# Per-bank and per-half splitting of the RMS-norm statistics and the output-projection residual, with a new PSUM bank for half the projection and a reordered early V and Q/K projection

A Trainium2 kernel in raw Bass, reviewed for correctness before it was run.

## The reference

~~~python
import numpy as np
import jax
import jax.numpy as jnp
def _softmax(x, axis=-1):
    return jax.nn.softmax(x, axis=axis)
def _gelu(x):
    return jax.nn.gelu(x, approximate=True)
def _silu(x):
    return jax.nn.silu(x)
def _sigmoid(x):
    return jax.nn.sigmoid(x)
def _layernorm(x, axis=-1, eps=1e-05):
    m = jnp.mean(x, axis=axis, keepdims=True)
    v = jnp.var(x, axis=axis, keepdims=True)
    return (x - m) / jnp.sqrt(v + eps)
def _scatter_add(tgt, idx, src, axis=0):
    return tgt.at[idx].add(src)
def _segment_sum(src, seg, n):
    return jax.ops.segment_sum(src, seg, n)
kernel_name = 'mk_seq_preln_d1_jaxref_r4_33fa9e'
def setup_inputs(seed: int=0):
    np.random.seed(seed)
    _w = jnp.asarray
    def _L0_attn_setup():
        import jax, jax.numpy as jnp
        import numpy as np
        NUM_HEADS = 4
        CHUNK = 64
        GATE_NORM = 16.0
        EPS = 1e-05
        def _xavier(key, fan_in, fan_out):
            gain = 2.0 ** (-2.5)
            limit = gain * np.sqrt(6.0 / (fan_in + fan_out))
            return jax.random.uniform(key, (fan_in, fan_out), jnp.float32, -limit, limit)
        def _to_chunks(t, B, H, NC, C):
            d = t.shape[-1]
            return t.reshape(B, H, NC, C, d).transpose(2, 0, 1, 3, 4)
        def _gla_forward(x, Wq, Wk, Wv, Wg, gk_w1, gk_w2, gk_b2, g_norm_w, Wo):
            B, L, D = x.shape
            H = NUM_HEADS
            C = CHUNK
            NC = L // C
            q = x @ Wq
            k = x @ Wk
            v = x @ Wv
            gk = jax.nn.log_sigmoid(x @ gk_w1 @ gk_w2 + gk_b2) / GATE_NORM
            def split_heads(t):
                return t.reshape(B, L, H, -1).transpose(0, 2, 1, 3)
            q, k, v, gk = map(split_heads, (q, k, v, gk))
            dk = q.shape[-1]
            scale = dk ** (-0.5)
            qc = _to_chunks(q, B, H, NC, C)
            kc = _to_chunks(k, B, H, NC, C)
            vc = _to_chunks(v, B, H, NC, C)
            gc = _to_chunks(gk, B, H, NC, C)
            Bcum = jnp.cumsum(gc, axis=3)
            causal = jnp.tril(jnp.ones((C, C), jnp.float32))
            def step(Hst, inp):
                qi, ki, vi, bi = inp
                qg = qi * jnp.exp(bi) * scale
                kg = ki * jnp.exp(-bi)
                o_inter = jnp.einsum('bhcd,bhde->bhce', qg, Hst)
                A = jnp.einsum('bhtd,bhsd->bhts', qg, kg) * causal
                o_intra = jnp.einsum('bhts,bhse->bhte', A, vi)
                b_last = bi[:, :, -1:, :]
                kH = ki * jnp.exp(b_last - bi)
                H_new = jnp.exp(b_last).transpose(0, 1, 3, 2) * Hst + jnp.einsum('bhcd,bhce->bhde', kH, vi)
                return (H_new, o_inter + o_intra)
            dv = v.shape[-1]
            H0 = jnp.zeros((B, H, dk, dv), jnp.float32)
            _, oc = jax.lax.scan(step, H0, (qc, kc, vc, Bcum))
            o = oc.transpose(1, 2, 0, 3, 4).reshape(B, H, L, dv)
            o = o.transpose(0, 2, 1, 3)
            rms = jnp.sqrt(jnp.mean(o * o, axis=-1, keepdims=True) + EPS)
            o_n = o / rms * g_norm_w
            g = (x @ Wg).reshape(B, L, H, dv)
            o = o_n * g * jax.nn.sigmoid(g)
            return o.reshape(B, L, H * dv) @ Wo
        key = jax.random.key(seed)
        ks = jax.random.split(key, 8)
        B, L, D = (4, 512, 256)
        Dk, Dv, R = (256, 512, 16)
        x = jax.random.normal(ks[0], (B, L, D), jnp.float32)
        return {'x': x, 'Wq': _xavier(ks[1], D, Dk), 'Wk': _xavier(ks[2], D, Dk), 'Wv': _xavier(ks[3], D, Dv), 'Wg': _xavier(ks[4], D, Dv), 'gk_w1': _xavier(ks[5], D, R), 'gk_w2': _xavier(ks[6], R, Dk), 'gk_b2': jnp.zeros((Dk,), jnp.float32), 'g_norm_w': jnp.ones((Dv // NUM_HEADS,), jnp.float32), 'Wo': _xavier(ks[7], Dv, D)}
    _L0_attn_in = _L0_attn_setup()
    def _L0_ffn_setup():
        import jax, jax.numpy as jnp
        import numpy as np
        D_MODEL, D_FF, RANK = (256, 1024, 64)
        B, S = (4, 1024)
        key = jax.random.key(seed)
        ks = jax.random.split(key, 7)
        return {'x': jax.random.normal(ks[0], (B, S, D_MODEL), dtype=jnp.float32), 'U1': jax.random.normal(ks[1], (D_MODEL, RANK), dtype=jnp.float32) * 0.02, 'V1': jax.random.normal(ks[2], (RANK, D_FF), dtype=jnp.float32) * 0.02, 'b1': jnp.zeros((D_FF,), dtype=jnp.float32), 'U2': jax.random.normal(ks[3], (D_FF, RANK), dtype=jnp.float32) * 0.02, 'V2': jax.random.normal(ks[4], (RANK, D_MODEL), dtype=jnp.float32) * 0.02, 'b2': jnp.zeros((D_MODEL,), dtype=jnp.float32)}
    _L0_ffn_in = _L0_ffn_setup()
    _d = {'L0_attn_x': _L0_attn_in['x'], 'L0_attn_Wq': _L0_attn_in['Wq'], 'L0_attn_Wk': _L0_attn_in['Wk'], 'L0_attn_Wv': _L0_attn_in['Wv'], 'L0_attn_Wg': _L0_attn_in['Wg'], 'L0_attn_gk_w1': _L0_attn_in['gk_w1'], 'L0_attn_gk_w2': _L0_attn_in['gk_w2'], 'L0_attn_gk_b2': _L0_attn_in['gk_b2'], 'L0_attn_g_norm_w': _L0_attn_in['g_norm_w'], 'L0_attn_Wo': _L0_attn_in['Wo'], 'L0_ffn_U1': _L0_ffn_in['U1'], 'L0_ffn_V1': _L0_ffn_in['V1'], 'L0_ffn_b1': _L0_ffn_in['b1'], 'L0_ffn_U2': _L0_ffn_in['U2'], 'L0_ffn_V2': _L0_ffn_in['V2'], 'L0_ffn_b2': _L0_ffn_in['b2']}
    _x0 = _d['L0_attn_x']
    _d['L0_attn_x'] = jax.random.normal(jax.random.fold_in(jax.random.key(seed), 1), (4, 1024, 256), dtype=_x0.dtype)
    del _x0
    return _d
def reference(L0_attn_x, L0_attn_Wq, L0_attn_Wk, L0_attn_Wv, L0_attn_Wg, L0_attn_gk_w1, L0_attn_gk_w2, L0_attn_gk_b2, L0_attn_g_norm_w, L0_attn_Wo, L0_ffn_U1, L0_ffn_V1, L0_ffn_b1, L0_ffn_U2, L0_ffn_V2, L0_ffn_b2):
    def _L0_attn_ref(x, Wq, Wk, Wv, Wg, gk_w1, gk_w2, gk_b2, g_norm_w, Wo):
        import jax, jax.numpy as jnp
        import numpy as np
        NUM_HEADS = 4
        CHUNK = 64
        GATE_NORM = 16.0
        EPS = 1e-05
        def _xavier(key, fan_in, fan_out):
            gain = 2.0 ** (-2.5)
            limit = gain * np.sqrt(6.0 / (fan_in + fan_out))
            return jax.random.uniform(key, (fan_in, fan_out), jnp.float32, -limit, limit)
        def _to_chunks(t, B, H, NC, C):
            d = t.shape[-1]
            return t.reshape(B, H, NC, C, d).transpose(2, 0, 1, 3, 4)
        def _gla_forward(x, Wq, Wk, Wv, Wg, gk_w1, gk_w2, gk_b2, g_norm_w, Wo):
            B, L, D = x.shape
            H = NUM_HEADS
            C = CHUNK
            NC = L // C
            q = x @ Wq
            k = x @ Wk
            v = x @ Wv
            gk = jax.nn.log_sigmoid(x @ gk_w1 @ gk_w2 + gk_b2) / GATE_NORM
            def split_heads(t):
                return t.reshape(B, L, H, -1).transpose(0, 2, 1, 3)
            q, k, v, gk = map(split_heads, (q, k, v, gk))
            dk = q.shape[-1]
            scale = dk ** (-0.5)
            qc = _to_chunks(q, B, H, NC, C)
            kc = _to_chunks(k, B, H, NC, C)
            vc = _to_chunks(v, B, H, NC, C)
            gc = _to_chunks(gk, B, H, NC, C)
            Bcum = jnp.cumsum(gc, axis=3)
            causal = jnp.tril(jnp.ones((C, C), jnp.float32))
            def step(Hst, inp):
                qi, ki, vi, bi = inp
                qg = qi * jnp.exp(bi) * scale
                kg = ki * jnp.exp(-bi)
                o_inter = jnp.einsum('bhcd,bhde->bhce', qg, Hst)
                A = jnp.einsum('bhtd,bhsd->bhts', qg, kg) * causal
                o_intra = jnp.einsum('bhts,bhse->bhte', A, vi)
                b_last = bi[:, :, -1:, :]
                kH = ki * jnp.exp(b_last - bi)
                H_new = jnp.exp(b_last).transpose(0, 1, 3, 2) * Hst + jnp.einsum('bhcd,bhce->bhde', kH, vi)
                return (H_new, o_inter + o_intra)
            dv = v.shape[-1]
            H0 = jnp.zeros((B, H, dk, dv), jnp.float32)
            _, oc = jax.lax.scan(step, H0, (qc, kc, vc, Bcum))
            o = oc.transpose(1, 2, 0, 3, 4).reshape(B, H, L, dv)
            o = o.transpose(0, 2, 1, 3)
            rms = jnp.sqrt(jnp.mean(o * o, axis=-1, keepdims=True) + EPS)
            o_n = o / rms * g_norm_w
            g = (x @ Wg).reshape(B, L, H, dv)
            o = o_n * g * jax.nn.sigmoid(g)
            return o.reshape(B, L, H * dv) @ Wo
        return _gla_forward(x, Wq, Wk, Wv, Wg, gk_w1, gk_w2, gk_b2, g_norm_w, Wo)
    def _L0_ffn_ref(x, U1, V1, b1, U2, V2, b2):
        import jax, jax.numpy as jnp
        import numpy as np
        D_MODEL, D_FF, RANK = (256, 1024, 64)
        B, S = (4, 1024)
        P = jnp.einsum('bsd,dr->bsr', x, U1)
        H = jax.nn.gelu(jnp.einsum('bsr,rf->bsf', P, V1) + b1)
        Q = jnp.einsum('bsf,fr->bsr', H, U2)
        return jnp.einsum('bsr,rd->bsd', Q, V2) + b2
    x = L0_attn_x
    x = x + _L0_attn_ref(_layernorm(x, axis=-1), L0_attn_Wq, L0_attn_Wk, L0_attn_Wv, L0_attn_Wg, L0_attn_gk_w1, L0_attn_gk_w2, L0_attn_gk_b2, L0_attn_g_norm_w, L0_attn_Wo)
    x = x + _L0_ffn_ref(_layernorm(x, axis=-1), L0_ffn_U1, L0_ffn_V1, L0_ffn_b1, L0_ffn_U2, L0_ffn_V2, L0_ffn_b2)
    return x
_drawn_inputs = setup_inputs
def setup_inputs(seed=0):
    import zlib
    import numpy as np
    out = dict(_drawn_inputs(seed))
    spreads = {'L0_attn_gk_b2': (0.0, 0.8),
     'L0_attn_g_norm_w': (1.0, 0.6),
     'L0_ffn_b1': (0.0, 0.8),
     'L0_ffn_b2': (0.0, 0.8)}
    factors = {'L0_attn_Wq': 3.814,
     'L0_attn_Wk': 3.784,
     'L0_attn_Wv': 3.803,
     'L0_attn_Wg': 3.805,
     'L0_attn_gk_w1': 8.0,
     'L0_attn_gk_w2': 8.0,
     'L0_attn_Wo': 3.799,
     'L0_ffn_U1': 8.0,
     'L0_ffn_V1': 8.0,
     'L0_ffn_U2': 8.0,
     'L0_ffn_V2': 8.0}
    for name, (base, spread) in spreads.items():
        noise = np.random.default_rng([zlib.crc32(name.encode()), seed]).standard_normal(out[name].shape)
        drawn = base * np.exp(spread * noise) if base else spread * noise
        out[name] = jnp.asarray(drawn.astype(out[name].dtype))
    for name, factor in factors.items():
        out[name] = (out[name] * factor).astype(out[name].dtype)
    return out
~~~

## The kernel before

This version passed the check below.

Parts that the change does not touch are left out, as marked.

~~~python
from contextlib import ExitStack
import concourse.bass as bass
from concourse import mybir
ALU = mybir.AluOpType
ACT = mybir.ActivationFunctionType
AX_X = mybir.AxisListType.X
F32 = mybir.dt.float32
F32R = mybir.dt.float32r
P = 128
ALL = slice(None)
CHUNK = 64
HEADS = 4
GATE_NORM = 16.0
EPS = 1e-5
def count_past(eng, sem, n):
    if not isinstance(n, int) or n > 0:
        eng.wait_ge(sem, n)
def build(nc, x, Wq, Wk, Wv, Wg, gk_w1, gk_w2, gk_b2, g_norm_w, Wo, U1, V1, b1, U2, V2, b2, out):
    B, L, D = x.shape
    DK = Wq.shape[1]
    DV = Wv.shape[1]
    R = gk_w1.shape[1]
    dk, dv = DK // HEADS, DV // HEADS
    RF, FF = V1.shape
    KC = D // P
    MC = DK // P
    FC = FF // P
    PAIRS = B // 2
    STEPS = PAIRS * L // P
    TOK = 2 * P
    SCALE = float(dk) ** -0.5
    assert (KC, MC, dv, dk, FC, PAIRS) == (2, 2, 128, 64, 8, 2)
    with ExitStack() as ctx:
        def sb(name, *shape):
            return ctx.enter_context(nc.sbuf_tensor(name, list(shape), F32))
        def sem(name):
            return ctx.enter_context(nc.semaphore(name))
        banks = [ctx.enter_context(nc.psum_tensor(f"bank{i}", [P, 512], F32)) for i in range(8)]
        def parts(name, *shape):
            return [ctx.enter_context(nc.sbuf_tensor(f"{name}_{x}", list(shape), F32R)) for x in ("hi", "lo")]
        wq, wk = sb("wq", P, KC, DK), sb("wk", P, KC, DK)
        wv, wg = sb("wv", P, KC, DV), sb("wg", P, KC, DV)
        w1, w2 = sb("w1", P, KC, 2, R), sb("w2", 4 * R, DK)
        wo = sb("wo", P, HEADS, D)
        u1, v1 = sb("u1", P, KC, 2, RF), sb("v1", P, FF)
        u2, v2 = sb("u2", P, FC, RF), sb("v2", P, D)
        wq_p, wk_p = parts("wq", P, KC, DK), parts("wk", P, KC, DK)
        wv_p, wg_p = parts("wv", P, KC, DV), parts("wg", P, KC, DV)
        wo_p, v1_p, u1_p = parts("wo", P, HEADS, D), parts("v1", P, FF), parts("u1", P, KC, 2 * RF)
        w2_p, v2_p = parts("w2", 4 * R, DK), parts("v2", P, D)
        w1_s = ctx.enter_context(nc.sbuf_tensor("w1_s", [P, KC, 2, 2, R], F32R))
        u2_s = ctx.enter_context(nc.sbuf_tensor("u2_s", [P, FC, 2, RF], F32R))
        gate_bias = sb("gate_bias", P, MC)
        norm_w = sb("norm_w", P, 1)
        ff_bias = sb("ff_bias", P, FC)
        out_bias = sb("out_bias", P, D)
        ident = sb("ident", P, P)
        causal = sb("causal", P, P)
        carry = sb("carry", P, MC * TOK)
        neg_half, eps, eps_sum = sb("neg_half", P, 8), sb("eps", P, 2), sb("eps_sum", P, 8)
        x_n = [sb(f"x_n{c}", P, 2, D) for c in range(2)]
        x_res = [sb(f"x_res{c}", P, 2, D) for c in range(2)]
        stats1, mv1, rstd1 = sb("stats1", P, 2, 6), sb("mv1", P, 2, 2), sb("rstd1", P, 2)
        var1 = sb("var1", P, 2)
        spare = sb("spare", P, 1)
        xn = sb("xn", P, 2, D)
        xnT = parts("xnT", P, KC, TOK)
        lowT = ctx.enter_context(nc.sbuf_tensor("lowT", [4 * R, TOK], F32R))
        absz, expz, log1 = sb("absz", P, MC, TOK), sb("expz", P, MC * TOK), sb("log1", P, MC * TOK)
        minz = sb("minz", P, MC, TOK)
        logsig, decay = sb("logsig", P, MC * TOK), sb("decay", P, MC * TOK)
        eb, enb = sb("eb", P, MC * TOK), sb("enb", P, MC * TOK)
        qg, kg = sb("qg", P, MC * TOK), sb("kg", P, MC * TOK)
        qs, kh = sb("qs", P, MC * TOK), sb("kh", P, MC * TOK)
        k0 = sb("k0", P, MC * 2, CHUNK)
        e01 = sb("e01", P, MC * 2)
        kht = sb("kht", P, 2, DK)
        vals = sb("vals", P, 2, DV)
        tanh_g, gate = sb("tanh_g", P, 2, DV), sb("gate", P, 2, DV)
        probs = sb("probs", P, 2, HEADS, P)
        state = [sb(f"state{c}", P, MC, 2, dv) for c in range(2)]
        sq, ssq = sb("sq", P, 2, HEADS * dv), sb("ssq", P, 2 * HEADS)
        meansq, rrms = sb("meansq", P, 2 * HEADS), sb("rrms", P, 2 * HEADS)
        y = sb("y", P, 2, DV)
        yT = parts("yT", P, 2, HEADS, P)
        x2 = [sb(f"x2_{c}", P, 2, D) for c in range(2)]
        x2b = sb("x2b", P, 2, D)
# ... lines 88 to 91 left out
        pT = ctx.enter_context(nc.sbuf_tensor("pT", [P, TOK], F32R))
# ... lines 93 to 102 left out
        def over_chunk(col):
            return col.to_broadcast([P, MC * 2, CHUNK])
        consts = sem("consts")
        wo_scaled = sem("wo_scaled")
        names = ("w1", "w2", "zb", "wv", "wq", "wk", "wg", "nw", "wo", "u1", "v1", "u2", "v2", "fb", "b2")
        in_of = {n: sem(f"in_{n}") for n in names}
        hi_of = {n: sem(f"hi_{n}") for n in ("w1", "w2", "wv", "wq", "wk", "wg", "wo", "u1", "v1", "u2", "v2")}
        split_of = {n: sem(f"split_{n}") for n in hi_of}
        x_in = [sem(f"x_in{c}") for c in range(2)]
# ... lines 112 to 116 left out
        z_ps, absz_done, expz_done, log1_done = map(sem, ("z_ps", "absz_done", "expz_done", "log1_done"))
        minz_done, logsig_done, decay_done = map(sem, ("minz_done", "logsig_done", "decay_done"))
        eb_done, enb_done = sem("eb_done"), sem("enb_done")
        v_ps, v_done = [sem(f"v_ps{j}") for j in range(2)], [sem(f"v_done{j}") for j in range(2)]
        q_ps, k_ps, qg_done, kg_done = map(sem, ("q_ps", "k_ps", "qg_done", "kg_done"))
        k0_done, kh_done, qs0_done, qs1_done, e01_done = map(
            sem, ("k0_done", "kh_done", "qs0_done", "qs1_done", "e01_done"))
        g_ps, tanh_done, gate_done = ([sem(f"{n}{j}") for j in range(2)] for n in ("g_ps", "tanh_done", "gate_done"))
        score_ps, probs_done = ([sem(f"{n}{j}") for j in range(2)] for n in ("score_ps", "probs_done"))
        kht_ps, kht_done = sem("kht_ps"), sem("kht_done")
        o_ps, sq_done, ssq_done, y_done = ([sem(f"{n}{j}") for j in range(2)] for n in ("o_ps", "sq_done", "ssq_done", "y_done"))
        state_ps, state_done = sem("state_ps"), sem("state_done")
        meansq_done, rrms_done = sem("meansq_done"), sem("rrms_done")
        yT_ps, yT_hi, yT_done = ([sem(f"{n}{j}") for j in range(2)] for n in ("yT_ps", "yT_hi", "yT_done"))
        proj_ps, x2_done, x2b_done = sem("proj_ps"), sem("x2_done"), sem("x2b_done")
        stats2_done, mv2_done, var2_done, rstd2_done, x2n_done = map(
            sem, ("stats2_done", "mv2_done", "var2_done", "rstd2_done", "x2n_done"))
        x2nT_ps, x2nT_hi, x2nT_done, pT_ps, pT_hi, pT_done = map(
            sem, ("x2nT_ps", "x2nT_hi", "x2nT_done", "pT_ps", "pT_hi", "pT_done"))
        h_ps, gelu_done, h_hi, h_lo = ([sem(f"{n}{b}") for b in range(4)] for n in ("h_ps", "gelu_done", "h_hi", "h_lo"))
        qT_ps, qT_hi, qT_done, ff_ps, res_done, stored = map(sem, ("qT_ps", "qT_hi", "qT_done", "ff_ps", "res_done", "stored"))
        x_dram = x.rearrange("(c j) (i p) d -> c i p j d", c=PAIRS, p=P)
        out_dram = out.rearrange("(c j) (i p) d -> c i p j d", c=PAIRS, p=P)
        def rows(w, n):
            return w.rearrange("(k p) n -> p k n", k=n)
        loads = [
            ("w1", w1[:, :, 0, :], rows(gk_w1, KC)), ("w1", w1[:, :, 1, :], rows(gk_w1, KC)),
            *(("w2", w2[r * R:(r + 1) * R, :], gk_w2) for r in range(4)),
            ("zb", gate_bias[:, :], gk_b2),
            ("wv", wv[:, :, :], rows(Wv, KC)), ("wq", wq[:, :, :], rows(Wq, KC)), ("wk", wk[:, :, :], rows(Wk, KC)),
            ("wg", wg[:, :, :], rows(Wg, KC)),
            ("nw", norm_w[:, :], g_norm_w.rearrange("(p a) -> p a", a=1)),
            ("wo", wo[:, :, :], rows(Wo, HEADS)),
            ("u1", u1[:, :, 0, :], rows(U1, KC)), ("u1", u1[:, :, 1, :], rows(U1, KC)),
            ("v1", v1[0:RF, :], V1), ("v1", v1[RF:P, :], V1),
            ("u2", u2[:, :, :], rows(U2, FC)),
# ... lines 153 to 183 left out
        N_CONSTS = 11
        def on(step):
            return not isinstance(step, int) or 0 <= step < STEPS
        def has_past(step):
            return not isinstance(step, int) or step >= PAIRS
        def has_future(step):
            return not isinstance(step, int) or step < STEPS - PAIRS
        def dve_takes_lo(step, b):
            return isinstance(step, int) and step >= STEPS - 2 and b % 2 == 1
        def v_order(step):
            return (0, 1) if isinstance(step, int) and step == 0 else (1, 0)
        def run(eng, slot, before=None):
            for t in range(-2, 2):
# ... lines 197 to 205 left out
        @block.sync
        def _(sp):
            def before(t):
                for name, dst, src in {-1: loads[:5], 0: loads[5:]}.get(t, ()):
                    sp.dma_start(dst, src).then_inc(in_of[name], 16)
            def load_x(s, i, c):
                count_past(sp, xn_done, s - 1)
                sp.dma_start(x_n[c][:, :, :], x_dram[c, i]).then_inc(x_in[c], 16)
            def slot(t, i, c):
                if on(t + 2):
                    load_x(t + 2, i + 1, c)
                if on(t):
                    count_past(sp, x2_done, t - 1)
                    sp.dma_start(x_res[c][:, :, :], x_dram[c, i]).then_inc(xres_in[c], 16)
                if on(t - 1):
                    j = i - 1 + c
                    sp.wait_ge(res_done, t)
                    sp.dma_start(out_dram[1 - c, j], res[:, :, :]).then_inc(stored, 16)
            run(sp, slot, before)
            sp.wait_ge(stored, 16 * STEPS)
        @block.gpsimd
        def _(pool):
            pool.memset(neg_half[:, :], -0.5).then_inc(consts, 1)
            pool.memset(eps[:, :], EPS).then_inc(consts, 1)
            pool.memset(eps_sum[:, :], EPS * dv).then_inc(consts, 1)
            pool.memset(ident[:, :], 0.0).then_inc(consts, 1)
            pool.memset(causal[:, :], 1.0).then_inc(consts, 1)
# ... lines 233 to 236 left out
                               base=0, pattern=[[1, P]], channel_multiplier=-1).then_inc(consts, 1)
            def before(t):
                for name in {-1: ("w1", "w2"), 0: ("wo",), 1: ("u1", "v1", "u2", "v2")}.get(t, ()):
                    weight_lo(pool, name)
            def slot(t, i, c):
                a, p, f, n = t, t + 1, t - 1, t + 2
                if on(n):
                    pool.wait_ge(mv1_done, n + 1)
                    pool.tensor_tensor(var1[:, :], mv1[:, :, 1], eps[:, 0:2], ALU.add).then_inc(var1_done, 1)
                    pool.wait_ge(var1_done, n + 1)
                    pool.tensor_tensor(rstd1[:, :], var1[:, :], neg_half[:, 0:2], ALU.pow).then_inc(rstd1_done, 1)
                if on(a):
                    for j in range(2):
                        pool.wait_ge(ssq_done[j], a + 1)
                    pool.tensor_tensor(meansq[:, :], ssq[:, :], eps_sum[:, :], ALU.add).then_inc(meansq_done, 1)
                    pool.wait_ge(meansq_done, a + 1)
                    pool.tensor_tensor(rrms[:, :], meansq[:, :], neg_half[:, :], ALU.pow).then_inc(rrms_done, 1)
                if on(f):
                    for b in range(4):
                        if not dve_takes_lo(f, b):
                            h_lo_part(pool, f, b)
                if on(p):
                    if isinstance(p, int) and p == 0:
                        weight_lo(pool, "wk")
                        weight_lo(pool, "wg")
                    if has_future(p):
                        pool.wait_ge(eb_done, p + 1)
                        count_past(pool, state_done, p)
                        pool.tensor_tensor(e01[:, :], ebc[:, :, 0, last], ebc[:, :, 1, last], ALU.mult).then_inc(e01_done, 1)
                    pool.wait_ge(qg_done, p + 1)
                    pool.tensor_tensor(qsc[:, :, 1, :], qgc[:, :, 1, :], over_chunk(ebc[:, :, 0, last:]), ALU.mult).then_inc(qs1_done, 1)
                    pool.wait_ge(kg_done, p + 1)
                    pool.tensor_tensor(k0[:, :, :], kgc[:, :, 0, :], over_chunk(ebc[:, :, 0, last:]), ALU.mult).then_inc(k0_done, 1)
                    if has_future(p):
                        pool.tensor_tensor(khc[:, :, 1, :], kgc[:, :, 1, :], over_chunk(ebc[:, :, 1, last:]), ALU.mult)
                        pool.wait_ge(k0_done, p + 1)
                        pool.tensor_tensor(khc[:, :, 0, :], k0[:, :, :], over_chunk(ebc[:, :, 1, last:]), ALU.mult).then_inc(kh_done, 1)
                if on(a):
                    pool.wait_ge(mv2_done, a + 1)
                    pool.tensor_tensor(var2[:, :], mv2[:, :, 1], eps[:, 0:2], ALU.add).then_inc(var2_done, 1)
                    pool.wait_ge(var2_done, a + 1)
                    pool.tensor_tensor(rstd2[:, :], var2[:, :], neg_half[:, 0:2], ALU.pow).then_inc(rstd2_done, 1)
                    count_past(pool, res_done, a)
                    if isinstance(a, int) and a == 0:
                        arrived(pool, "b2")
                    pool.tensor_tensor(x2b[:, :, :], x2[c][:, :, :], out_bias[:, :].unsqueeze(1).to_broadcast([P, 2, D]), ALU.add).then_inc(x2b_done, 1)
            run(pool, slot, before)
        @block.scalar
        def _(act):
# ... lines 286 to 288 left out
            def slot(t, i, c):
                a, p, f = t, t + 1, t - 1
                if on(p):
                    act.wait_ge(xnT_ps, p + 1)
                    act.activation(xnT[0][:, :, :].rearrange("p k s -> p (k s)"), banks[5][:, :], ACT.Copy).then_inc(xnT_hi, 1)
                    if isinstance(p, int) and p == 0:
                        for name in ("wv", "wq", "wk"):
# ... lines 296 to 316 left out
                if on(a):
                    for j in range(2):
                        act.wait_ge(o_ps[j], a + 1)
                        for h in range(HEADS):
                            e = slice(h * dv, (h + 1) * dv)
                            sq_sum = act.activation(sq[:, j, e], banks[j][:, e], ACT.Square, accum_out=ssq[:, j * HEADS + h:j * HEADS + h + 1])
                        sq_sum.then_inc(ssq_done[j], 1)
                if on(p):
                    act.wait_ge(decay_done, p + 1)
                    act.activation(eb[:, :], decay[:, :], ACT.Exp, scale=1.0 / GATE_NORM).then_inc(eb_done, 1)
                    act.activation(enb[:, :], decay[:, :], ACT.Exp, scale=-1.0 / GATE_NORM).then_inc(enb_done, 1)
                if on(f):
                    if isinstance(f, int) and f == 0:
                        arrived(act, "fb")
                    for b in range(4):
                        act.wait_ge(h_ps[b], f + 1)
                        for k in range(2):
                            fc = 2 * b + k
                            g = act.activation(hT[:, fc, :], banks[4 + b][:, k * TOK:(k + 1) * TOK], ACT.Gelu_apprx_tanh, bias=ff_bias[:, fc:fc + 1])
                        g.then_inc(gelu_done[b], 1)
                if on(p):
                    for j in v_order(p):
                        act.wait_ge(v_ps[j], p + 1)
                        act.activation(vals[:, j, :], banks[2 + j][:, :], ACT.Copy).then_inc(v_done[j], 1)
                    if isinstance(p, int) and p == 0:
                        for name in ("wo", "u1", "v1"):
                            weight_hi(act, name)
                if on(a):
                    for j in range(2):
                        act.wait_ge(yT_ps[j], a + 1)
                        act.activation(yT[0][:, j, :, :].rearrange("p h s -> p (h s)"), banks[6 + j][:, :], ACT.Copy).then_inc(yT_hi[j], 1)
                if on(p):
                    for j in range(2):
# ... lines 350 to 353 left out
        def _(dve):
# ... lines 355 to 360 left out
            def slot(t, i, c):
                a, p, f, n = t, t + 1, t - 1, t + 2
                if on(p):
                    dve.wait_ge(xnT_hi, p + 1)
                    dve.tensor_tensor(xnT[1][:, :, :].rearrange("p k s -> p (k s)"), banks[5][:, :],
                                      xnT[0][:, :, :].rearrange("p k s -> p (k s)").bitcast(F32), ALU.subtract).then_inc(xnT_done, 1)
                if on(f):
                    dve.wait_ge(rstd2_done, f + 1)
# ... lines 369 to 371 left out
                if on(a):
                    for hh in range(2):
                        dve.wait_ge(score_ps[hh], a + 1)
                        dve.tensor_tensor(probs[:, hh, :, :], banks[hh][:, :].rearrange("p (g s) -> p g s", g=4),
                                          causal[:, :].unsqueeze(1).to_broadcast([P, 4, P]), ALU.mult).then_inc(probs_done[hh], 1)
                if on(p):
                    dve.wait_ge(low_ps, p + 1)
# ... lines 379 to 397 left out
                if on(p):
                    if isinstance(p, int) and p == 0:
                        weight_lo(dve, "wq")
                    dve.wait_ge(absz_done, p + 1)
                    for m in range(MC):
                        mz = dve.tensor_scalar(minz[:, m, :], banks[3][:, m * TOK:(m + 1) * TOK], gate_bias[:, m:m + 1], 0.0, ALU.add, ALU.min)
                    mz.then_inc(minz_done, 1)
                if on(f):
                    dve.wait_ge(pT_ps, f + 1)
# ... lines 407 to 409 left out
                if on(p):
                    dve.wait_ge(log1_done, p + 1)
                    dve.wait_ge(minz_done, p + 1)
                    dve.tensor_tensor(logsig[:, :], minz[:, :, :].rearrange("p m s -> p (m s)"), log1[:, :], ALU.subtract).then_inc(logsig_done, 1)
                    dve.wait_ge(logsig_done, p + 1)
                    dve.tensor_tensor_scan(decay[:, :], carry[:, :], logsig[:, :], 0.0, ALU.mult, ALU.add).then_inc(decay_done, 1)
                if on(a) and has_future(a):
                    dve.wait_ge(state_ps, a + 1)
                    dve.wait_ge(e01_done, a + 1)
                    for m in range(MC):
                        for j in range(2):
                            g = m * 2 + j
                            st = dve.scalar_tensor_tensor(out=state[c][:, m, j, :], in0=state[c][:, m, j, :], scalar=e01[:, g:g + 1],
                                                          in1=banks[2][:, g * dv:(g + 1) * dv], op0=ALU.mult, op1=ALU.add)
                    st.then_inc(state_done, 1)
                if on(a):
                    dve.wait_ge(rrms_done, a + 1)
                    for hh in range(2):
                        for g in range(4):
                            m, j = g // 2, g % 2
                            h = 2 * m + hh
                            yj = dve.scalar_tensor_tensor(out=y[:, j, h * dv:(h + 1) * dv], in0=banks[hh][:, g * dv:(g + 1) * dv],
                                                          scalar=rrms[:, hh * 4 + g:hh * 4 + g + 1],
                                                          in1=gate[:, j, h * dv:(h + 1) * dv], op0=ALU.mult, op1=ALU.mult)
                        yj.then_inc(y_done[hh], 1)
                if on(f):
                    for b in range(2):
                        fc = slice(2 * b, 2 * b + 2)
                        dve.wait_ge(gelu_done[b], f + 1)
                        dve.tensor_copy(hT_p[0][:, fc, :], hT[:, fc, :]).then_inc(h_hi[b], 1)
                        if dve_takes_lo(f, b):
                            h_lo_part(dve, f, b)
                if on(f):
                    for b in range(2, 4):
                        fc = slice(2 * b, 2 * b + 2)
                        dve.wait_ge(gelu_done[b], f + 1)
                        dve.tensor_copy(hT_p[0][:, fc, :], hT[:, fc, :]).then_inc(h_hi[b], 1)
                        if dve_takes_lo(f, b):
                            h_lo_part(dve, f, b)
                if on(n):
                    dve.wait_ge(rstd1_done, n + 1)
                    count_past(dve, xnT_ps, n)
                    for j in range(2):
                        xj = dve.tensor_scalar(xn[:, j, :], x_n[c][:, j, :], mv1[:, j, 0:1], rstd1[:, j:j + 1], ALU.subtract, ALU.mult)
                    xj.then_inc(xn_done, 1)
                if on(p):
                    if isinstance(p, int) and p == 0:
                        arrived(dve, "nw")
                        arrived(dve, "wo")
                        dve.tensor_scalar(wo[:, :, :], wo[:, :, :], norm_w[:, 0:1], 0.5 * float(dv) ** 0.5, ALU.mult, ALU.mult).then_inc(wo_scaled, 1)
                    dve.wait_ge(q_ps, p + 1)
                    dve.wait_ge(eb_done, p + 1)
                    dve.scalar_tensor_tensor(out=qg[:, :], in0=banks[4][:, :], scalar=SCALE, in1=eb[:, :], op0=ALU.mult, op1=ALU.mult).then_inc(qg_done, 1)
                    dve.wait_ge(k_ps, p + 1)
                    dve.wait_ge(enb_done, p + 1)
                    dve.tensor_tensor(kg[:, :], banks[5][:, :], enb[:, :], ALU.mult).then_inc(kg_done, 1)
                    dve.wait_ge(qg_done, p + 1)
                    dve.tensor_copy(qsc[:, :, 0, :], qgc[:, :, 0, :]).then_inc(qs0_done, 1)
                if on(a):
                    for j in range(2):
                        dve.wait_ge(yT_hi[j], a + 1)
                        dve.tensor_tensor(yT[1][:, j, :, :].rearrange("p h s -> p (h s)"), banks[6 + j][:, :],
                                          yT[0][:, j, :, :].rearrange("p h s -> p (h s)").bitcast(F32), ALU.subtract).then_inc(yT_done[j], 1)
                if on(p):
                    for j in range(2):
                        dve.wait_ge(tanh_done[j], p + 1)
                        dve.scalar_tensor_tensor(out=gate[:, j, :], in0=tanh_g[:, j, :], scalar=1.0, in1=banks[j][:, :],
                                                 op0=ALU.add, op1=ALU.mult).then_inc(gate_done[j], 1)
                if on(f):
                    dve.wait_ge(qT_ps, f + 1)
                    dve.tensor_copy(qT[0][:, :], banks[2][:, 0:TOK]).then_inc(qT_hi, 1)
                    dve.wait_ge(qT_hi, f + 1)
                    dve.tensor_tensor(qT[1][:, :], banks[2][:, 0:TOK], qT[0][:, :].bitcast(F32), ALU.subtract).then_inc(qT_done, 1)
                if on(a):
                    dve.wait_ge(proj_ps, a + 1)
                    dve.wait_ge(xres_in[c], 16 * (i + 1))
                    dve.tensor_tensor(x2[c][:, :, :].rearrange("p j d -> p (j d)"), banks[3][:, :],
                                      x_res[c][:, :, :].rearrange("p j d -> p (j d)"), ALU.add).then_inc(x2_done, 1)
                    dve.wait_ge(x2_done, a + 1)
                    for j in range(2):
                        st = dve.bn_stats(stats2[:, j, :], x2[c][:, j, :])
                    st.then_inc(stats2_done, 1)
                    dve.wait_ge(stats2_done, a + 1)
                    dve.tensor_copy(spare[:, :], stats2[:, 1, 0:1])
                    for j in range(2):
                        st = dve.bn_aggr(mv2[:, j, :], stats2[:, j, :])
                    st.then_inc(mv2_done, 1)
                if on(f):
                    dve.wait_ge(ff_ps, f + 1)
                    dve.wait_ge(x2b_done, f + 1)
                    count_past(dve, stored, 16 * f)
                    dve.tensor_tensor(res[:, :, :].rearrange("p j d -> p (j d)"), banks[4][:, :],
                                      x2b[:, :, :].rearrange("p j d -> p (j d)"), ALU.add).then_inc(res_done, 1)
            run(dve, slot)
        @block.tensor
        def _(pe):
            pe.wait_ge(consts, N_CONSTS)
            mm = nc.tensor.matmul
            def mm3(out, left, right, first=True, last=True):
                mm(out, left[0], right[0], start=first, stop=False)
                mm(out, left[0], right[1], start=False, stop=False)
                return mm(out, left[1], right[0], start=False, stop=last)
            def split(name, step):
                if isinstance(step, int) and step == 0:
                    pe.wait_ge(split_of[name], 1)
            def both(t, *at):
                return [x[at] for x in t]
            def slot(t, i, c):
# ... lines 518 to 525 left out
                if on(a):
# ... lines 527 to 531 left out
                    for g in range(4):
                        m, j = g // 2, g % 2
                        for hh in range(2):
                            r, at = slice(hh * dk, hh * dk + dk), g * P
                            mm(banks[hh][:, at:at + P], kgt[r, m, j, :], qgt[r, m, j, :], start=True, stop=True)
                    for g in range(4):
                        m, j = g // 2, g % 2
                        for hh in range(2):
                            r, at = slice(hh * dk, hh * dk + dk), g * P
                            s = mm(banks[hh][0:CHUNK, at + CHUNK:at + P], k0[r, g, :], qgt[r, m, j, CHUNK:], start=True, stop=True)
                            if g == 3:
                                s.then_inc(score_ps[hh], 1)
                if on(a) and has_future(a):
                    pe.wait_ge(kh_done, a + 1)
                    for j in range(2):
                        for m in range(MC):
                            s = nc.tensor.transpose(banks[2][:, j * DK + m * P:j * DK + (m + 1) * P], kht_in[:, m, j, :], ident[:, :])
                    s.then_inc(kht_ps, 1)
                if on(p):
                    pe.wait_ge(xnT_done, p + 1)
                    count_past(pe, yT_done[0], a)
                    split("w1", p)
                    for k in range(KC):
                        for x in range(2):
                            s = mm(banks[6][0:4 * R, 0:TOK], w1_s[:, k, :, :, :].rearrange("p b a r -> p (b a r)"), xnT[x][:, k, :],
                                   start=(k == x == 0), stop=(k == x == 1))
                    s.then_inc(low_ps, 1)
                if on(f):
                    pe.wait_ge(x2n_done, f + 1)
                    for k in range(KC):
                        for j in range(2):
                            s = nc.tensor.transpose(banks[3][:, k * TOK + j * P:k * TOK + (j + 1) * P], x2n[:, j, k * P:(k + 1) * P], ident[:, :])
                    s.then_inc(x2nT_ps, 1)
                if on(a):
                    pe.wait_ge(v_done[0], a + 1)
                    pe.wait_ge(v_done[1], a + 1)
                    for hh in range(2):
                        pe.wait_ge(probs_done[hh], a + 1)
                        for g in range(4):
                            m, j = g // 2, g % 2
                            h = 2 * m + hh
                            o = mm(banks[hh][:, g * dv:(g + 1) * dv], probs[:, hh, g, :], vals[:, j, h * dv:(h + 1) * dv],
                               start=(g == 0), stop=not has_past(a), skip_group_check=True)
                        if not has_past(a):
                            o.then_inc(o_ps[hh], 1)
                if on(p):
                    pe.wait_ge(low_done, p + 1)
# ... lines 579 to 592 left out
                if on(a) and has_past(a):
                    pe.wait_ge(qs0_done, a + 1)
                    pe.wait_ge(qs1_done, a + 1)
                    for g in range(4):
                        m, j = g // 2, g % 2
                        for hh in range(2):
                            r = slice(hh * dk, hh * dk + dk)
                            s = mm(banks[hh][:, g * dv:(g + 1) * dv], qst[r, m, j, :], state[c][r, m, j, :],
                                   start=False, stop=True, skip_group_check=True)
                            if g == 3:
                                s.then_inc(o_ps[hh], 1)
                if on(a) and has_future(a):
                    pe.wait_ge(kht_done, a + 1)
                    for m in range(MC):
                        for j in range(2):
                            for hh in range(2):
                                h = 2 * m + hh
                                s = mm(banks[2][hh * dk:(hh + 1) * dk, (m * 2 + j) * dv:(m * 2 + j + 1) * dv],
                                       kht[:, j, h * dk:(h + 1) * dk], vals[:, j, h * dv:(h + 1) * dv], start=True, stop=True)
                    s.then_inc(state_ps, 1)
                if on(f):
                    pe.wait_ge(pT_done, f + 1)
                    split("v1", f)
                    for b in range(4):
                        if b == 3:
                            count_past(pe, yT_done[1], a)
                        for k in range(2):
                            fc = 2 * b + k
                            for x in range(2):
                                s = mm(banks[4 + b][:, k * TOK:(k + 1) * TOK], v1_p[x][:, fc * P:(fc + 1) * P], pT[:, :], start=(x == 0), stop=(x == 1))
                        s.then_inc(h_ps[b], 1)
                if on(p):
                    split("wv", p)
                    for j in v_order(p):
                        if j == 0:
                            if has_future(a):
                                count_past(pe, state_done, a + 1)
                        else:
                            pe.wait_ge(minz_done, p + 1)
                        for k in range(KC):
                            s = mm3(banks[2 + j][:, :], both(xnT, ALL, k, slice(j * P, j * P + P)), both(wv_p, ALL, k), k == 0, k == KC - 1)
                        s.then_inc(v_ps[j], 1)
                    for b, w, done in ((0, wq_p, q_ps), (1, wk_p, k_ps)):
                        split("wq" if b == 0 else "wk", p)
                        if on(f):
                            pe.wait_ge(gelu_done[b], f + 1)
                        for m in range(MC):
                            for k in range(KC):
                                s = mm3(banks[4 + b][:, m * TOK:(m + 1) * TOK], both(w, ALL, k, slice(m * P, m * P + P)), both(xnT, ALL, k), k == 0, k == KC - 1)
                        s.then_inc(done, 1)
                if on(a):
                    pe.wait_ge(y_done[0], a + 1)
                    pe.wait_ge(y_done[1], a + 1)
                    for j in range(2):
                        if on(f):
                            pe.wait_ge(gelu_done[2 + j], f + 1)
                        for h in range(HEADS):
                            s = nc.tensor.transpose(banks[6 + j][:, h * P:(h + 1) * P], y[:, j, h * dv:(h + 1) * dv], ident[:, :])
                        s.then_inc(yT_ps[j], 1)
                if on(p):
                    split("wg", p)
                    for j in range(2):
                        for k in range(KC):
                            s = mm3(banks[j][:, :], both(xnT, ALL, k, slice(j * P, j * P + P)), both(wg_p, ALL, k), k == 0, k == KC - 1)
                        s.then_inc(g_ps[j], 1)
                if on(f):
                    if on(p):
                        pe.wait_ge(v_done[0], p + 1)
                    split("u2", f)
                    for b in range(4):
                        pe.wait_ge(h_lo[b], f + 1)
                        for fc in (2 * b, 2 * b + 1):
                            for x in range(2):
                                s = mm(banks[2][:, 0:TOK], u2_s[:, fc, :, :].rearrange("p a r -> p (a r)"), hT_p[x][:, fc, :],
                                       start=(fc == x == 0), stop=(fc == FC - 1 and x == 1))
                    s.then_inc(qT_ps, 1)
                if on(a):
                    if on(p):
                        pe.wait_ge(v_done[1], p + 1)
                    for j in range(2):
                        pe.wait_ge(yT_done[j], a + 1)
                        split("wo", a)
                        for h in range(HEADS):
                            s = mm3(banks[3][:, j * D:(j + 1) * D], both(yT, ALL, j, h), both(wo_p, ALL, h), h == 0, h == HEADS - 1)
                    s.then_inc(proj_ps, 1)
                if on(f):
                    if on(p):
                        pe.wait_ge(qg_done, p + 1)
                    pe.wait_ge(qT_done, f + 1)
                    split("v2", f)
                    for j in range(2):
                        s = mm3(banks[4][:, j * D:(j + 1) * D], both(qT, ALL, slice(j * P, j * P + P)), both(v2_p, ALL, ALL))
                    s.then_inc(ff_ps, 1)
            run(pe, slot)
_INS = ['L0_attn_x', 'L0_attn_Wq', 'L0_attn_Wk', 'L0_attn_Wv', 'L0_attn_Wg', 'L0_attn_gk_w1', 'L0_attn_gk_w2', 'L0_attn_gk_b2',
        'L0_attn_g_norm_w', 'L0_attn_Wo', 'L0_ffn_U1', 'L0_ffn_V1', 'L0_ffn_b1', 'L0_ffn_U2', 'L0_ffn_V2', 'L0_ffn_b2']
_COLUMNS = ['L0_attn_gk_b2', 'L0_ffn_b1']
def kernel(**inputs):
# ... lines 691 to 696 left out
    for name in _INS:
# ... lines 698 to 702 left out
        args.append(nc.dram_tensor(f"in_{name}_dram", a.shape, _mybir.dt.from_np(a.dtype), kind="ExternalInput").ap())
    args.append(nc.dram_tensor("out_dram", inputs['L0_attn_x'].shape, _mybir.dt.float32, kind="ExternalOutput").ap())
# ... lines 705 to 708 left out
~~~

## The change

The change shortens waits in the gated-linear-attention pipeline. The RMS-norm statistics are computed separately for each output bank, so the Vector engine can scale bank 0 while bank 1 is still being squared. The output projection puts its two token halves in banks 3 and 6 with one semaphore each, so the residual add and `bn_stats` of the first half overlap the matmuls of the second. At pipeline step 1 the Q and K projections go ahead of V, so that they need not wait for the state update to leave bank 2.

~~~diff
--- before.py
+++ after.py
@@ -56,9 +56,9 @@
         out_bias = sb("out_bias", P, D)
         ident = sb("ident", P, P)
         causal = sb("causal", P, P)
         carry = sb("carry", P, MC * TOK)
-        neg_half, eps, eps_sum = sb("neg_half", P, 8), sb("eps", P, 2), sb("eps_sum", P, 8)
+        neg_half, eps, eps_sum = sb("neg_half", P, HEADS), sb("eps", P, 2), sb("eps_sum", P, HEADS)
         x_n = [sb(f"x_n{c}", P, 2, D) for c in range(2)]
         x_res = [sb(f"x_res{c}", P, 2, D) for c in range(2)]
         stats1, mv1, rstd1 = sb("stats1", P, 2, 6), sb("mv1", P, 2, 2), sb("rstd1", P, 2)
         var1 = sb("var1", P, 2)
@@ -125,11 +125,12 @@
         score_ps, probs_done = ([sem(f"{n}{j}") for j in range(2)] for n in ("score_ps", "probs_done"))
         kht_ps, kht_done = sem("kht_ps"), sem("kht_done")
         o_ps, sq_done, ssq_done, y_done = ([sem(f"{n}{j}") for j in range(2)] for n in ("o_ps", "sq_done", "ssq_done", "y_done"))
         state_ps, state_done = sem("state_ps"), sem("state_done")
-        meansq_done, rrms_done = sem("meansq_done"), sem("rrms_done")
+        meansq_done, rrms_done = ([sem(f"{n}{hh}") for hh in range(2)] for n in ("meansq_done", "rrms_done"))
         yT_ps, yT_hi, yT_done = ([sem(f"{n}{j}") for j in range(2)] for n in ("yT_ps", "yT_hi", "yT_done"))
-        proj_ps, x2_done, x2b_done = sem("proj_ps"), sem("x2_done"), sem("x2b_done")
+        proj_ps, x2_done = ([sem(f"{n}{j}") for j in range(2)] for n in ("proj_ps", "x2_done"))
+        x2b_done = sem("x2b_done")
         stats2_done, mv2_done, var2_done, rstd2_done, x2n_done = map(
             sem, ("stats2_done", "mv2_done", "var2_done", "rstd2_done", "x2n_done"))
         x2nT_ps, x2nT_hi, x2nT_done, pT_ps, pT_hi, pT_done = map(
             sem, ("x2nT_ps", "x2nT_hi", "x2nT_done", "pT_ps", "pT_hi", "pT_done"))
@@ -214,9 +215,9 @@
             def slot(t, i, c):
                 if on(t + 2):
                     load_x(t + 2, i + 1, c)
                 if on(t):
-                    count_past(sp, x2_done, t - 1)
+                    count_past(sp, x2_done[1], t - 1)
                     sp.dma_start(x_res[c][:, :, :], x_dram[c, i]).then_inc(xres_in[c], 16)
                 if on(t - 1):
                     j = i - 1 + c
                     sp.wait_ge(res_done, t)
@@ -245,13 +246,14 @@
                     pool.tensor_tensor(var1[:, :], mv1[:, :, 1], eps[:, 0:2], ALU.add).then_inc(var1_done, 1)
                     pool.wait_ge(var1_done, n + 1)
                     pool.tensor_tensor(rstd1[:, :], var1[:, :], neg_half[:, 0:2], ALU.pow).then_inc(rstd1_done, 1)
                 if on(a):
-                    for j in range(2):
-                        pool.wait_ge(ssq_done[j], a + 1)
-                    pool.tensor_tensor(meansq[:, :], ssq[:, :], eps_sum[:, :], ALU.add).then_inc(meansq_done, 1)
-                    pool.wait_ge(meansq_done, a + 1)
-                    pool.tensor_tensor(rrms[:, :], meansq[:, :], neg_half[:, :], ALU.pow).then_inc(rrms_done, 1)
+                    for hh in range(2):
+                        mine = slice(hh * HEADS, (hh + 1) * HEADS)
+                        pool.wait_ge(ssq_done[hh], a + 1)
+                        pool.tensor_tensor(meansq[:, mine], ssq[:, mine], eps_sum[:, :], ALU.add).then_inc(meansq_done[hh], 1)
+                        pool.wait_ge(meansq_done[hh], a + 1)
+                        pool.tensor_tensor(rrms[:, mine], meansq[:, mine], neg_half[:, :], ALU.pow).then_inc(rrms_done[hh], 1)
                 if on(f):
                     for b in range(4):
                         if not dve_takes_lo(f, b):
                             h_lo_part(pool, f, b)
@@ -422,10 +424,10 @@
                             st = dve.scalar_tensor_tensor(out=state[c][:, m, j, :], in0=state[c][:, m, j, :], scalar=e01[:, g:g + 1],
                                                           in1=banks[2][:, g * dv:(g + 1) * dv], op0=ALU.mult, op1=ALU.add)
                     st.then_inc(state_done, 1)
                 if on(a):
-                    dve.wait_ge(rrms_done, a + 1)
                     for hh in range(2):
+                        dve.wait_ge(rrms_done[hh], a + 1)
                         for g in range(4):
                             m, j = g // 2, g % 2
                             h = 2 * m + hh
                             yj = dve.scalar_tensor_tensor(out=y[:, j, h * dv:(h + 1) * dv], in0=banks[hh][:, g * dv:(g + 1) * dv],
@@ -480,14 +482,13 @@
                     dve.tensor_copy(qT[0][:, :], banks[2][:, 0:TOK]).then_inc(qT_hi, 1)
                     dve.wait_ge(qT_hi, f + 1)
                     dve.tensor_tensor(qT[1][:, :], banks[2][:, 0:TOK], qT[0][:, :].bitcast(F32), ALU.subtract).then_inc(qT_done, 1)
                 if on(a):
-                    dve.wait_ge(proj_ps, a + 1)
                     dve.wait_ge(xres_in[c], 16 * (i + 1))
-                    dve.tensor_tensor(x2[c][:, :, :].rearrange("p j d -> p (j d)"), banks[3][:, :],
-                                      x_res[c][:, :, :].rearrange("p j d -> p (j d)"), ALU.add).then_inc(x2_done, 1)
-                    dve.wait_ge(x2_done, a + 1)
-                    for j in range(2):
+                    for j in range(2):
+                        dve.wait_ge(proj_ps[j], a + 1)
+                        dve.tensor_tensor(x2[c][:, j, :], banks[3 + 3 * j][:, 0:D], x_res[c][:, j, :], ALU.add).then_inc(x2_done[j], 1)
+                        dve.wait_ge(x2_done[j], a + 1)
                         st = dve.bn_stats(stats2[:, j, :], x2[c][:, j, :])
                     st.then_inc(stats2_done, 1)
                     dve.wait_ge(stats2_done, a + 1)
                     dve.tensor_copy(spare[:, :], stats2[:, 1, 0:1])
@@ -548,9 +549,9 @@
                             s = nc.tensor.transpose(banks[2][:, j * DK + m * P:j * DK + (m + 1) * P], kht_in[:, m, j, :], ident[:, :])
                     s.then_inc(kht_ps, 1)
                 if on(p):
                     pe.wait_ge(xnT_done, p + 1)
-                    count_past(pe, yT_done[0], a)
+                    count_past(pe, x2_done[1], a)
                     split("w1", p)
                     for k in range(KC):
                         for x in range(2):
                             s = mm(banks[6][0:4 * R, 0:TOK], w1_s[:, k, :, :, :].rearrange("p b a r -> p (b a r)"), xnT[x][:, k, :],
@@ -621,26 +622,30 @@
                             for x in range(2):
                                 s = mm(banks[4 + b][:, k * TOK:(k + 1) * TOK], v1_p[x][:, fc * P:(fc + 1) * P], pT[:, :], start=(x == 0), stop=(x == 1))
                         s.then_inc(h_ps[b], 1)
                 if on(p):
-                    split("wv", p)
-                    for j in v_order(p):
-                        if j == 0:
-                            if has_future(a):
-                                count_past(pe, state_done, a + 1)
-                        else:
-                            pe.wait_ge(minz_done, p + 1)
-                        for k in range(KC):
-                            s = mm3(banks[2 + j][:, :], both(xnT, ALL, k, slice(j * P, j * P + P)), both(wv_p, ALL, k), k == 0, k == KC - 1)
-                        s.then_inc(v_ps[j], 1)
-                    for b, w, done in ((0, wq_p, q_ps), (1, wk_p, k_ps)):
-                        split("wq" if b == 0 else "wk", p)
-                        if on(f):
-                            pe.wait_ge(gelu_done[b], f + 1)
-                        for m in range(MC):
+                    def project_v():
+                        split("wv", p)
+                        for j in v_order(p):
+                            if j == 0:
+                                if has_future(a):
+                                    count_past(pe, state_done, a + 1)
+                            else:
+                                pe.wait_ge(minz_done, p + 1)
                             for k in range(KC):
-                                s = mm3(banks[4 + b][:, m * TOK:(m + 1) * TOK], both(w, ALL, k, slice(m * P, m * P + P)), both(xnT, ALL, k), k == 0, k == KC - 1)
-                        s.then_inc(done, 1)
+                                s = mm3(banks[2 + j][:, :], both(xnT, ALL, k, slice(j * P, j * P + P)), both(wv_p, ALL, k), k == 0, k == KC - 1)
+                            s.then_inc(v_ps[j], 1)
+                    def project_qk():
+                        for b, w, done in ((0, wq_p, q_ps), (1, wk_p, k_ps)):
+                            split("wq" if b == 0 else "wk", p)
+                            if on(f):
+                                pe.wait_ge(gelu_done[b], f + 1)
+                            for m in range(MC):
+                                for k in range(KC):
+                                    s = mm3(banks[4 + b][:, m * TOK:(m + 1) * TOK], both(w, ALL, k, slice(m * P, m * P + P)), both(xnT, ALL, k), k == 0, k == KC - 1)
+                            s.then_inc(done, 1)
+                    for project in (project_qk, project_v) if isinstance(p, int) and p == 1 else (project_v, project_qk):
+                        project()
                 if on(a):
                     pe.wait_ge(y_done[0], a + 1)
                     pe.wait_ge(y_done[1], a + 1)
                     for j in range(2):
@@ -672,10 +677,10 @@
                     for j in range(2):
                         pe.wait_ge(yT_done[j], a + 1)
                         split("wo", a)
                         for h in range(HEADS):
-                            s = mm3(banks[3][:, j * D:(j + 1) * D], both(yT, ALL, j, h), both(wo_p, ALL, h), h == 0, h == HEADS - 1)
-                    s.then_inc(proj_ps, 1)
+                            s = mm3(banks[3 + 3 * j][:, 0:D], both(yT, ALL, j, h), both(wo_p, ALL, h), h == 0, h == HEADS - 1)
+                        s.then_inc(proj_ps[j], 1)
                 if on(f):
                     if on(p):
                         pe.wait_ge(qg_done, p + 1)
                     pe.wait_ge(qT_done, f + 1)
~~~

## The check

The check is the build for the chip, then a run in the instruction-level simulator with its race detector on. The run must end, and the outputs must be finite and agree with the reference within bounds. The ways it can end:

A. it passes
B. a data race: two accesses to the same memory (SBUF, PSUM or DRAM) that nothing orders, a PSUM bank conflict among them
C. a semaphore race: a wait that different increments can meet, or an increment or clear that is not ordered with a wait and can change what the wait sees
D. deadlock or hang: instructions wait on each other for ever, whether the build finds the cycle, the simulator stops, or the run times out
E. NaN or inf turns up in an output or on the way
F. wrong values: finite, but they differ from the reference by more than the check allows
G. a read of memory that was never written or still holds another tile's data, or an access out of bounds
H. the build refuses the kernel: no space, an operand or instruction that the hardware rules do not allow, or a check of the builder such as low-precision accumulation
I. the chip stops the program with an error

## The review, before the run

**Bank 6, the place that deserves the least trust.** It now holds four things per slot: low, h (b=2), yT (j=0) and projection half 1.
- yT to projection: PE passes `pe.wait_ge(yT_done[j], a + 1)` with j=0 before it reaches j=1. DVE's `yT_done[0]` itself follows `yT_hi[0]`, so both the ACT and DVE reads are over.
- Projection to the next slot's low: `count_past(pe, x2_done[1], a)` covers the read at step a-1. PE also waits `xnT_done` at p+1 just before. DVE issues that after the previous slot's `x2`, so no cycle can form.
- Tail slots without p skip low, so h (b=2) is the next writer. It waits `pT_done`, which follows x2n, rstd2, mv2, stats2 and `x2_done[1]` of the same step f = a-1. Ordered.
- Low to h: PE waits `low_done` before z. h to yT: `gelu_done[2 + j]`. At a=0 there is no f, and low has already been read.

**Bank 3.** Half 0 writes columns 0:256 after `v_done[1]`, or in the last slot after x2nT has been consumed. The next writer is x2nT of the same step, behind `x2n_done`. Columns 256:512 are no longer written by the projection, and the new add reads only `[:, 0:D]`. DVE reads bank 3 while PE writes bank 6, so there is no conflict.

**RMS split.** ACT writes `ssq[:, j * HEADS + h]` with j as the bank, and DVE reads `rrms[:, hh * 4 + g]`. Both match `mine = slice(hh * HEADS, (hh + 1) * HEADS)`.
- `ssq_done[hh]` sits on the fourth square of its bank. DVE's read of bank 0 overlaps only ACT's read of bank 1.
- Reuse of ssq, meansq and rrms one step later runs through rrms_done, y_done, PE, the next o_ps and ssq_done.
- wg overwrites banks 0 and 1 only after both y_done waits.
- `neg_half` and `eps_sum` have four columns. The visible uses take 4 or 0:2. The const count is unchanged.

**x2 and x_res.** DVE waits `x2_done[0]` before it issues half 1, so `x2_done[1]` implies both reads of `x_res`. SP's `count_past(sp, x2_done[1], t - 1)` is therefore enough. Pool reads x2 after `mv2_done`. Rewriting `x2[c]` two steps later follows DVE's earlier `x2b_done` wait. `stats2_done` remains on the second `bn_stats`, as before.

**Swap at p=1 (t=0, a=0, f=-1).** The Q/K matmuls write banks 4 and 5 with no gelu wait.
- The previous contents are q and k of step 0. The step-0 scores consume qg, kg and k0 earlier in PE order, so DVE has read both banks.
- xnT of step 1 in bank 5 is covered by `xnT_done`.
- qg and kg are overwritten only after q_ps and k_ps. By then PE has passed the scores and the kh wait, so Pool has finished reading them too.
- V keeps its waits on `state_done` ≥ 1 and `minz_done` ≥ 2. DVE produces both before qg, and neither needs V, so nothing cycles.
- ACT's `v_order(1)` is (1, 0), the same as PE's. Symbolic p keeps the old order. The closures assign only their own locals.

**Counts.** Each of the new `proj_ps[j]`, `x2_done[j]`, `meansq_done[hh]` and `rrms_done[hh]` rises by 1 per step. Every wait asks for a+1, or, in the backward-looking cases, for a (PE's) or t - 1 (SP's). Four semaphores are added to roughly 140, against the 256 on the core, of which some are reserved.

**PSUM accumulation.** Each projection half opens with start at h=0 and closes on the last `mm3`, alone in its bank. Values and numerics are unchanged.

**Remaining risk.** Some omitted lines could still name a former single semaphore, or place pT in a bank whose guard matters here. The chain through x2n covers pT in any of the affected banks.

Chances: A 90, B 4, C 1, D 2, E 0.5, F 1, G 0.5, H 1, I 0.

Forecast: A.

## The result

The version passed the check.

## Which parts matter

Each of these was run through the same check:

- the change without its part at lines 249 to 253 (from `for j in range(2):`) of the kernel before: was refused by the build ("AssertionError: tensor_tensor free size mismatch: AP[0] has 8 elements per partition, AP[2] has 4 elements per partition /   line 227, in build: @block.gpsimd /   line 284, in _: run(pool, slot, before)")

## Why

The version passed, and apart from increments in omitted lines (such as that of `x2n_done`) the lines shown give an order for each changed access. One run leaves a part out. The build refused it with "tensor_tensor free size mismatch: AP[0] has 8 elements per partition, AP[2] has 4 elements per partition". That shows only that the old full-width Pool instructions do not build against the four-column constants. The rest rests on reading the code and on the pass.

**Bank 6 as the home of projection half 1.**
- Before it: PE loops j upward and waits `pe.wait_ge(yT_done[j], a + 1)`. `yT_done[0]`, which closes the reads of the transposed y in bank 6, is past before j=1 writes there.
- After it, with p on: the low-rank matmul of slot t waits `count_past(pe, x2_done[1], a)`. At t=1 that asks for 1, the add of step 0.
- After it, with p off: the next writer shown is the hidden layer's b=2. PE has by then passed `pe.wait_ge(x2n_done, f + 1)`. The way back from there is rstd2, var2, mv2, stats2, `x2_done[1]`.
- The new wait cannot stall the pipeline. `xnT_done`, awaited one line earlier, comes from a DVE instruction placed after the previous slot's residual add.
- For the same reason, keeping the old `yT_done[0]` guard would probably have been covered too, because DVE itself waits on each `x2_done[j]` before it goes on. This was not run.

**Half addressing.** PE writes `banks[3 + 3 * j][:, 0:D]` and DVE reads the same expression after `dve.wait_ge(proj_ps[j], a + 1)`. Had one side kept `j * D` columns of bank 3, half 1 would have been read from bytes this projection never wrote. This was not run.

**`x_res` reuse.** SP reloads at step t after `count_past(sp, x2_done[1], t - 1)`, which means the half-1 adds of steps 0 to t-2 are finished. DVE waits `x2_done[0]` before it issues half 1, so the second semaphore covers both reads. Waiting on `x2_done[0]` would have left half 1's read unguarded by that wait (not run).

**RMS split.** ACT puts bank j's four sums at `j * HEADS + h`, Pool works on `slice(hh * HEADS, (hh + 1) * HEADS)`, and DVE reads `hh * 4 + g`. These are the same columns. `rrms_done[0]` follows `ssq_done[0]`, so ACT has left bank 0 when DVE reads it. An interleaved slice in the Pool loop would have read sums of bank 1 that `ssq_done[0]` does not cover, and left some of bank 0's norms uncomputed at `rrms_done[0]` (not run).

**Q/K before V at p == 1.** The Q/K matmuls of that slot no longer come after the `minz_done` and `state_done` waits. What protects banks 4 and 5 is `pe.wait_ge(xnT_done, p + 1)`. DVE issues that subtract after the qg and kg products of the slot before, and it also ends the reads of xnT in bank 5. f is -1, so no Gelu holds those banks. On the Pool side, the printed wait on `qs1_done` is skipped at a=0, because `has_past(0)` is false. PE does wait `kh_done`, which comes later in Pool's order, before `q_ps` lets DVE rewrite qg. V keeps its own waits, and DVE gives both before it waits for `q_ps`.

**Not settled.** No run weakens a semaphore, so none shows which waits are needed and which are redundant. No timing is shown, so the intended gain is open.

## On a chip

A simulator pass does not show how the engines' real timing falls on the shared banks. The Trainium skill's page on PSUM says that two engines meeting in one bank and quadrant are not stalled but raise an error, and that colliding reads mostly return wrong data, so the new uses of banks 0, 1, 3 and 6 rest on the semaphores read in the code. Whether the change is faster on a chip rests on nothing shown.

## The review in hindsight

The forecast was right. The deciding step was listing the uses of bank 6 in order and giving each pair a wait, including the tail slots where low is skipped and the chain through `x2n_done` gives the order.

One step is weaker than it needed to be. For banks 4 and 5 at p=1 the review says "The step-0 scores consume qg, kg and k0 earlier in PE order, so DVE has read both banks." The waits in front of the scores are not printed, so this leans on a presumption. The printed `pe.wait_ge(xnT_done, p + 1)` closes both banks at once, since DVE issues that subtract after the step-0 products. In its argument for the swap the review used this wait only for xnT in bank 5. The conclusion stands.

The kh argument for Pool's reads of qg was sound, and it matters there because the printed wait on `qs1_done` is skipped at a=0.

## What to carry to other kernels

When a result moves to another PSUM bank, list that bank's users in slot order and name a wait for each neighbouring pair, including the first and last slots where some users drop out. When one semaphore becomes two, check that the half a later reuse waits on implies the other half. When a block is moved ahead of another, find which waits it used to inherit from the block in front and what still covers it. When operands are cut in width, change every instruction that takes their full width together: here the build refused the version in which the Pool instructions were left wide.
